# A change to a kernel

A Trainium2 kernel in raw Bass. Each change is traced through the code before it is run; then its result is given, and at the end why.

## The inputs

From the reference program:

~~~python
kernel_name = 'mk_vit_tower_postln_d1_tok_img768_r4_3446f7'
~~~

The reference program's inputs, by name, type and shape:

~~~text
x: float32 [64, 3, 128, 128]
L0_tok_patch_w: float32 [192, 3, 16, 16]
L0_tok_patch_b: float32 [192]
L0_tok_ln_g: float32 [192]
L0_tok_ln_b: float32 [192]
L0_tok_qkv_w: float32 [192, 576]
L0_tok_qkv_b: float32 [576]
L0_tok_proj_w: float32 [192, 192]
L0_tok_proj_b: float32 [192]
L0_tok_ff1_w: float32 [192, 768]
L0_tok_ff1_b: float32 [768]
L0_tok_ff2_w: float32 [768, 192]
L0_tok_ff2_b: float32 [192]
L0_attn_w_qkv: float32 [192, 576]
L0_attn_b_qkv: float32 [576]
L0_attn_w_proj: float32 [192, 192]
L0_attn_b_proj: float32 [192]
L0_ffn_Wg: float32 [3, 192]
L0_ffn_W1: float32 [3, 192, 768]
L0_ffn_b1: float32 [3, 768]
L0_ffn_W2: float32 [3, 768, 192]
L0_ffn_b2: float32 [3, 192]
~~~

## The kernel

This version passes the check below. Parts that the changes do not touch are left out, as marked.

~~~python
from collections import namedtuple
from contextlib import ExitStack
import numpy as np
import concourse.bass as bass
from concourse import mybir
F32 = mybir.dt.float32
F32R = mybir.dt.float32r
BF16 = mybir.dt.bfloat16
F16 = mybir.dt.float16
I32 = mybir.dt.int32
ACT = mybir.ActivationFunctionType
ALU = mybir.AluOpType
AX = mybir.AxisListType
P = 128
IMGS, TOK = 64, 64
D, FF, NH, DH = 192, 768, 12, 16
FA, FB = 128, 64
TILE = 512
NT = IMGS * TOK // TILE
BLK = TILE // P
NC = FF // P
PC = 3 * 16 * 16 // P
EPS = 1e-5
NE = 3
GRP = TILE // TOK
NB = IMGS // GRP + NE - 1
SLOTS = NB * GRP
W_FF = NC * 4 * P
# ... lines 29 to 33 left out
HA = FA // DH
HBN = NH - HA
VW = 2 * DH + 2
# ... lines 37 to 46 stand in the diff
def need(eng, sem, value):
    if isinstance(value, int) and value <= 0:
        return
    eng.wait_ge(sem, value)
def tiles(eng, body, last, peeled=1):
    for t in range(peeled):
        body(t, t % 2)
    pairs = (NT - 1 - peeled) // 2
    with eng.Fori(0, pairs) as i:
        body(2 * i + peeled, peeled % 2)
        body(2 * i + peeled + 1, (peeled + 1) % 2)
    for t in range(peeled + 2 * pairs, last + 1):
        body(t, t % 2)
# ... lines 60 to 75 left out
class Memory:
    def __init__(self, nc, stage, semaphores, at=0):
        self.nc, self.stage, self.semaphores, self.at = nc, stage, semaphores, at
    def sb(self, name, shape, dt):
        size = -(-int(np.prod(shape[1:])) * SIZES[dt] // 32) * 32
        at, self.at = self.at, self.at + size
        assert self.at <= SBUF, (self.stage, name, self.at)
        return self.nc.alloc_sbuf_tensor_at(f"{self.stage}_{name}", shape, dt, offset=BASE + at)
# ... lines 84 to 98 stand in the diff
    xh = m.sb("xh", [P, 2, PC, TILE], F32R)
    xl = m.sb("xl", [P, 2, PC, TILE], F32R)
    wraw = m.sb("wraw", [P, PC * D], F32)
    wh = m.sb("wh", [P, PC * D], F32R)
    wl = m.sb("wl", [P, PC * D], F32R)
    m.at = G
    cst = m.sb("cst", [P, 3, D], F32)
    lnb = m.sb("lnb", [P, D], F32)
    ident = m.sb("ident", [P, P], F32)
    half = m.sb("half", [P, BLK], F32)
# ... lines 109 to 113 left out
    rstd = m.sb("rstd", [P, BLK], F32)
    z = m.sb("z", [P, BLK, D], F32)
    x0 = m.sb("x0", [P, BLK, 2 * P], F32)
    m.at = OUT
# ... lines 118 to 122 left out
    s_wh, s_wl, s_pos, s_half = m.sem("w_hi"), m.sem("w_lo"), m.sem("pos_ready"), m.sem("half_ready")
    s_ld = m.sems("patches_loaded", 2)
    s_first = m.sems("first_patches_loaded", PC // 2)
    s_hi, s_lo, s_emb, s_y = m.sem("patch_hi"), m.sem("patch_lo"), m.sem("embedded"), m.sem("emb_read")
    s_st, s_ag, s_ve, s_rs, s_z, s_x0, s_dup = (m.sem(n) for n in
        ("stats", "aggr", "var_eps", "rstd", "centered", "x0_ready", "x0_dup"))
    s_tr, s_oh, s_ol = m.sem("transposed"), m.sem("out_hi"), m.sem("out_lo")
    s_st_out = stored
    def sync(sp):
        sp.dma_start(wraw[:], w_patch).then_inc(s_w, 16)
        for k in range(PC // 2):
            sp.dma_start(raw[:, 0, 2 * k:2 * k + 2], patches[0][:, 2 * k:2 * k + 2]).then_inc(s_first[k], 16)
        sp.dma_start(cst[:], rows[:, 0:3]).then_inc(s_const, 16)
        sp.dma_start(lnb[:], rows[:, 3]).then_inc(s_const, 16)
        sp.dma_start(ident[:], ident_d).then_inc(s_const, 16)
        def load(t, u):
            split = PC // 2 * (t - 1)
            need(sp, s_lo, split if isinstance(t, int) else sp.snap(split))
            src = patches[t] if isinstance(t, int) else patches[bass.ds(t, 1)].squeeze(0)
            sp.dma_start(raw[:, u], src).then_inc(s_ld[u], 16)
        sp.dma_start(raw[:, 1], patches[1]).then_inc(s_ld[1], 16)
        with sp.Fori(0, 3) as i:
            load(2 * i + 2, 0)
            load(2 * i + 3, 1)
    def gpsimd(pool):
        nc.gpsimd.memset(half[:], -0.5).then_inc(s_half, 1)
        pool.wait_ge(s_half, 1)
        def factor(t):
            pool.wait_ge(s_ve, t + 1)
            need(pool, s_x0, BLK * t)
            nc.gpsimd.tensor_tensor(rstd[:], ve[:], half[:], ALU.pow).then_inc(s_rs, 1)
        def store(t, u):
            pool.wait_ge(s_oh, 2 * t + 2)
            pool.wait_ge(s_ol, 2 * t + 2)
            dst = state_out[:, :, bass.ds(t * TILE, TILE)]
            pool.dma_start(dst, out[:, u].bitcast(F32)).then_inc(s_st_out[u], 16)
        def body(t, u):
            if not (isinstance(t, int) and t == NT):
                factor(t)
            if not (isinstance(t, int) and t == 0):
                store(t - 1, 1 - u)
        tiles(pool, body, NT)
    def scalar(act):
        def split(t, u):
            first = isinstance(t, int) and t == 0
# ... lines 168 to 183 left out
        def body(t, u):
            if not (isinstance(t, int) and t >= NT - 1):
                split(t + 1, 1 - u)
            if not (isinstance(t, int) and t < 2):
                finish(t - 2, u)
            if not (isinstance(t, int) and not 1 <= t <= NT):
                duplicate(t - 1)
            if isinstance(t, int) and t == NT:
                for k in range(following.parts):
                    following.hi(act, k)
# ... lines 194 to 198 left out
    def vector(dve):
# ... lines 200 to 235 left out
        def body(t, u):
            if not (isinstance(t, int) and t >= NT - 1):
                split(t + 1, 1 - u)
            if not (isinstance(t, int) and t == NT):
                normalize(t, u)
            if isinstance(t, int) and t == NT:
                for k in range(following.parts):
                    following.lo(dve, k)
            if not (isinstance(t, int) and t == 0):
                finish(t - 1, 1 - u)
# ... lines 246 to 252 left out
    def tensor(pe):
# ... lines 254 to 267 left out
        def transpose(t, u):
            if isinstance(t, int) and t == 0:
                pe.wait_ge(s_const, 48)
            pe.wait_ge(s_dup, t + 1)
            need(pe, s_oh, 2 * t)
            need(pe, s_ol, 2 * t)
            for k in range(2):
                for b in range(BLK):
                    last = nc.tensor.transpose(tr[:, k, P * b:P * b + P], x0[:, b, P * k:P * k + P], ident[:])
                last.then_inc(s_tr, 1)
        def body(t, u):
            if not (isinstance(t, int) and t == NT - 1):
                embed(t + 1, 1 - u)
            transpose(t, u)
# ... lines 282 to 295 stand in the diff
    out = m.sb("out", [P, 2, 3, TILE], F32R)
    bias = m.sb("bias", [P, NC + 2], F32)
    idraw = m.sb("idraw", [P, 2 * P], F32)
    ident = m.sb("ident", [P, 2, P], F32R)
# ... lines 300 to 303 left out
    s_w = m.sems("w_loaded", NC)
    s_wh, s_wl, s_idl, s_id, s_bias = (m.sem(n) for n in ("w_hi", "w_lo", "ident_loaded", "ident_ready", "bias_loaded"))
    s_ld = m.sems("x_loaded", 2)
    s_hid, s_g, s_gh, s_gl, s_ff2 = (m.sem(n) for n in ("hidden", "gelu", "gelu_hi", "gelu_lo", "second_used"))
    s_oh, s_ol, s_half, s_sum = m.sem("out_hi"), m.sem("out_lo"), m.sem("low_product_out"), m.sem("halves_added")
    s_st = stored
    if operands:
        q, kb, vb = operands
        s_blank, s_zero, s_ones = m.sem("blank"), m.sem("zeroed"), m.sem("ones")
        ZW = 2048
        m.at = FREE
# ... lines 315 to 318 left out
    if experts:
        w_exp, b1, b2, blob1, blob2 = experts
        m.at = FREE
# ... lines 322 to 324 left out
        s_er, s_eh, s_el, s_es, s_eb = (m.sem(n) for n in
            ("expert_loaded", "expert_hi", "expert_lo", "expert_stored", "expert_biases"))
    CH = W_FF // NC
    def chunk(w, f):
        return w[:, CH * f:CH * f + CH]
    def w1(f):
        a, b = slice(CH * f, CH * f + P), slice(CH * f + P, CH * f + 2 * P)
        return wh[:, a], wl[:, a], wh[:, b], wl[:, b]
    def w2(w, f, k):
        at = CH * f + 2 * P + P * k
        return w[:, at:at + P]
    def piece(t, u):
        return (2 * FF, (t - 1) * (W_MOE // 2), (t - 1) * (W1C // 2)) if u else (
            NC * D, (t - 2) * (W_MOE // 2) + 2 * FF, (t - 2) * (W2C // 2))
# ... lines 339 to 347 stand in the diff
        dve.wait_ge(s_wh, f + 1)
# ... lines 349 to 356 stand in the diff
        eng.wait_ge(s_es, 16 * 2 * 2 * NE)
    def zeroed(eng):
        eng.wait_ge(s_zero, 16 * len(spans))
    def sync(sp, following):
        def load(t, u):
# ... lines 362 to 371 stand in the diff
            load(0, 0)
        load(1, 1)
        if experts:
# ... lines 375 to 387 stand in the diff
                for k in range(2 * (t - 2), min(2 * (t - 1), len(spans))):
                    clear(k)
                load(t, t % 2)
            return
        def load_piece(t, u):
            n, at, to = piece(t, u)
            sp.wait_ge(s_el, t)
            sp.dma_start(eraw[:, 0:n], w_exp[:, bass.ds(at, n)]).then_inc(s_er, 16)
# ... lines 396 to 402 left out
        sp.wait_ge(given[0], 16 * NT)
        for t in range(2, NT):
# ... lines 405 to 416 stand in the diff
            if with_piece(t):
                n = piece(t, u)[0]
# ... lines 419 to 422 left out
            pool.wait_ge(s_ol, 2 * t + 2)
            pool.dma_start(state_out[:, :, bass.ds(t * TILE, TILE)], out[:, u].bitcast(F32)).then_inc(s_st[u], 16)
        tiles(pool, store, NT - 1)
        if operands:
            pool.wait_ge(s_zero, 16 * len(spans))
            for par in range(2):
                ones = vb[TOK * par:TOK * par + TOK].rearrange("p a i k h w -> p (a i) k h w")
                nc.gpsimd.memset(ones[:, :, 0::3, :, 2 * DH + par:2 * DH + par + 1], 1.0).then_inc(s_ones, 1)
# ... lines 431 to 439 stand in the diff
            if operands and isinstance(t, int) and t < 2:
                act.wait_ge(given[u], 16 * NT // 2)
            need(act, s_st[u], 8 * (t - u))
            nc.scalar.activation(out[:, u, 0], acc[u][0][:], ACT.Identity, bias=bias[:, NC:NC + 1]).then_inc(s_oh, 1)
            nc.scalar.copy(out[0:FB, u, 2].bitcast(F32), acc[u][1][FB:P]).then_inc(s_half, 1)
# ... lines 445 to 447 left out
        def body(t, u):
# ... lines 449 to 451 left out
            for f in range(NC):
# ... lines 453 to 465 left out
                    nc.scalar.copy(eh[:, 0:n], eraw[:, 0:n]).then_inc(s_eh, 1)
                if isinstance(t, int) and t == NT - 1 and f < following.parts:
# ... lines 468 to 476 stand in the diff
        def finish(t, u):
            dve.wait_ge(s_oh, 2 * t + 1)
            nc.vector.scalar_tensor_tensor(out=out[:, u, 1], in0=acc[u][0][:], scalar=bias[:, NC:NC + 1],
                                           in1=out[:, u, 0].bitcast(F32), op0=ALU.add,
                                           op1=ALU.subtract).then_inc(s_ol, 1)
            dve.wait_ge(s_half, t + 1)
            nc.vector.scalar_tensor_tensor(out=acc[u][1][0:FB], in0=acc[u][1][0:FB], scalar=bias[0:FB, NC + 1:],
                                           in1=out[0:FB, u, 2].bitcast(F32), op0=ALU.add, op1=ALU.add).then_inc(s_sum, 1)
        def finish_rest(t, u):
            dve.wait_ge(s_oh, 2 * t + 2)
            nc.vector.tensor_tensor(out[FB:P, u, 2], acc[u][1][0:FB], out[0:FB, u, 2].bitcast(F32),
                                    ALU.subtract).then_inc(s_ol, 1)
        def body(t, u):
# ... lines 490 to 507 left out
    def tensor(pe):
        def second(t, u, f):
# ... lines 510 to 515 left out
            if f == NC - 1 and isinstance(t, int) and t == 0:
                pe.wait_ge(s_id, 1)
# ... lines 518 to 523 left out
            nc.tensor.matmul(acc[u][0][:], w2(wl, f, 0), h, start=False, stop=False)
# ... lines 525 to 527 left out
        def body(t, u):
            if isinstance(t, int) and t == NT:
                for f in range(LAG):
                    second(t - 1, 1 - u, f + NC - LAG)
                return
            need(pe, s_ld[u], (t - u) * 8 + 16)
            for f in range(NC):
                n = NC * u + f
# ... lines 536 to 541 stand in the diff
                    second(t, u, f - LAG)
                elif not (isinstance(t, int) and t == 0):
# ... lines 544 to 552 stand in the diff
    PLACED = [16 * 16, 16 * 4, 16 * 10]
    LASTS = NT * BLK
# ... lines 555 to 561 stand in the diff
        m.at = FREE
    cols = m.sb("cols", [P, 7], F32)
    idf = m.sb("idf", [P, P], F32)
    idh = m.sb("idh", [P, P], F16)
    idr = m.sb("idr", [P, 2, D if normed else P], F32R)
    neg = m.sb("neg", [P, P], F32R)
    one = m.sb("one", [P, 1], BF16)
    idraw = m.sb("idraw", [P, 2 * (D if normed else P)], F32)[:]
    if normed:
        rows = m.sb("rows", [P, D], F32)
        sel = m.sb("sel", [P, 2], F32)
# ... lines 573 to 577 left out
        half = m.sb("half", [P, 1], F32)
        rstd = m.sb("rstd", [P, 1], F32)
        out = m.sb("out", [P, 2, D], F32)
    else:
        m.at = FREE
# ... lines 583 to 597 stand in the diff
    assert m.at <= OUT
    m.at = OUT
    ot = m.sb("ot", [P, 2, 3, TILE], F32R)
    q, kb, vb = operands
# ... lines 602 to 608 left out
    s_wl, s_wh, s_c0, s_c, s_id = (m.sem(n) for n in ("w_lo", "w_hi", "biases_loaded", "consts_loaded", "ident"))
    s_w = m.sems("w_loaded", 4)
    s_x, s_res0 = m.sems("x_loaded", 2), m.sems("first_res_loaded", 2)
    s_xa, s_res = m.sems("x_loaded_by_act", 2), m.sems("res_loaded_by_act", 2)
    s_one, s_pl, s_pre = m.sem("one"), m.sems("kq_placed", 3), m.sem("preloaded")
    s_qk, s_qkh, s_qkl = m.sem("qk"), m.sem("qk_hi"), m.sem("qk_lo")
    s_v, s_va, s_vr, s_vb2, s_vr2, s_vc, s_vpa, s_vpp = (m.sem(n) for n in
        ("v", "v_first", "v_rest", "v_second", "v_rest2", "v_third", "v_placed_act", "v_placed_pool"))
    s_sc, s_mx, s_sub, s_ex, s_eh, s_el = (m.sem(n) for n in ("scores", "max", "sub", "exp", "e_hi", "e_lo"))
    s_t, s_th, s_tl, s_pv, s_rc, s_nm = (m.sem(n) for n in
        ("e_transposed", "et_hi", "et_lo", "pv", "recip", "normed"))
    s_ot, s_oth, s_otl, s_pj = m.sem("o_transposed"), m.sem("ot_hi"), m.sem("ot_lo"), m.sem("projected")
    s_oh, s_ol = m.sem("out_hi"), m.sem("out_lo")
    s_st = stored
    if normed:
        s_y, s_bs, s_ag, s_ve, s_rt, s_mm, s_half = (m.sem(n) for n in
            ("y", "stats", "aggr", "var_eps", "rstd", "mean", "half"))
        s_me = m.sem("means_out")
    def weights(at):
# ... lines 628 to 637 left out
    def placed(t, j):
        return PLACED[j] * t if j == 2 else PLACED[j] * (t + 1)
# ... lines 640 to 660 left out
        if normed or j not in (0, 3):
# ... lines 662 to 668 left out
    def place_values(copy, t, u, v, i, par, sem):
        src = vt[TOK * i:TOK * i + TOK, v].rearrange("p b t (h c d) -> p (b t) h c d", c=2, d=DH)[:, :, :, par]
        dst = vb[TOK * par:TOK * par + TOK, u, i, 6 * v:6 * v + 6, :, DH * par:DH * par + DH]
        copy(dst, src).then_inc(sem, 1)
    def place_k(eng, u, b, g, r, sem, heads=range(4)):
        for hh in heads:
            for i in range(2):
                at = TOK * i + DH * hh
                eng.dma_start(kb[at:at + DH, u, g, hh].bitcast(F32),
                              ks[r + DH * hh:r + DH * hh + DH, b, i].bitcast(F32)).then_inc(sem, 16)
    def place_q(eng, u, b, g, r, sem):
        for i in range(2):
            to = q[TOK * i:TOK * i + TOK, u, g].rearrange("p k (s n) -> p (k s) n", n=P)[:, :, TOK * i:TOK * i + TOK]
            src = ks[r:r + TOK, b, i].rearrange("p k (s n) -> p (k s) n", n=TOK)
            eng.dma_start(to.bitcast(F32), src.bitcast(F32)).then_inc(sem, 16)
    def load_weights(sp):
        w_d = w_att.rearrange("p (a b) -> p a b", a=2)
        for k in range(WCH):
            sp.dma_start(part(wraw, k), part(w_d, k)).then_inc(s_w[k], 16)
    def weights_hi(act, k):
        act.wait_ge(s_w[k], 16)
        nc.scalar.copy(part(wh, k), part(wraw, k)).then_inc(s_wh, 1)
# ... lines 691 to 701 stand in the diff
        sp.dma_start(idraw, ident_d[0]).then_inc(s_c, 16)
        sp.dma_start(idf[:], ident_d[1]).then_inc(s_c, 16)
        if normed:
            sp.dma_start(rows[:], rows_d).then_inc(s_c, 16)
            sp.dma_start(sel[:], sel_d).then_inc(s_c, 16)
        for k in range(2):
            ff.input_read(sp, k)
            sp.wait_ge(given[k], 16)
            sp.dma_start(x[:, k].bitcast(F32), state_in[:, :, k * TILE:k * TILE + TILE]).then_inc(s_x[k], 16)
        for to, src in preload:
# ... lines 712 to 728 left out
        def body(t, u):
            place_first(t + 1, 1 - u)
            place_rest(t + 1, 1 - u)
        if not normed:
            ff.zeroed(sp)
        made(0, 1)
        place_q(sp, 0, 1, 0, 0, s_pl[1])
        place_q(sp, 0, 1, 1, TOK, s_pl[1])
        place_k(sp, 0, 0, 0, 0, s_pl[0], range(3))
# ... lines 738 to 740 left out
        body(0, 0)
        body(1, 1)
        with sp.Fori(0, 2) as i:
# ... lines 744 to 757 stand in the diff
        def second_rest(t, v):
            pool.wait_ge(s_vb2, 2 * t + v + 1)
            nc.gpsimd.tensor_tensor(vr[:, 1], vr[:, 0], vt[:, v, :, 1], ALU.subtract).then_inc(s_vr2, 1)
# ... lines 761 to 763 left out
        def place_own(n, t, u, v, i):
# ... lines 765 to 768 left out
            place_values(same(i), t, u, v, i, i, s_vpp)
            if i == 1:
                pool.wait_ge(s_vpp, 4 * t + 2 * v + 2)
        def slot(t, u, j):
# ... lines 773 to 780 left out
            if normed and not (isinstance(n, int) and not 3 <= n < LASTS + 3):
                pool.wait_ge(s_ve, n - 2)
                nc.gpsimd.tensor_tensor(rstd[:], ve[:], half[:], ALU.pow).then_inc(s_rt, 1)
# ... lines 784 to 789 left out
            if with_norm:
                pool.wait_ge(s_oh, n - 3)
                pool.dma_start(hidden[bass.ds((n - 4) * P, P), :], out[:, j % 2]).then_inc(s_st[j % 2], 16)
            if j == 0 and out_of(t, j) is not None:
                pool.wait_ge(s_oh, 2 * (t - 1))
                pool.wait_ge(s_ol, 2 * (t - 1))
                pool.dma_start(state_out[:, :, bass.ds((t - 2) * TILE, TILE)], out[:, 0].bitcast(F32)).then_inc(s_st[0], 16)
        second_rest(0, 0)
# ... lines 798 to 807 stand in the diff
            need(act, s_pl[j], placed(t - 1, j))
            if j == 2 and isinstance(t, int) and t == 1:
                act.wait_ge(s_kp, PLACED[2])
            nc.scalar.activation(ks[:, j, :, 0], projected(t, j)[:].rearrange("p (i n) -> p i n", i=2), ACT.Identity, bias=cols[:, j:j + 1]).then_inc(s_qkh, 1)
        def value_first(t, v):
            k = 2 * t + v
            src = pv[:, 0:2 * D].rearrange("p (b d) -> p b d", b=2)
            act.wait_ge(s_v, k + 1)
            need(act, s_vpa, 2 * (k - 1))
            need(act, s_vpp, 2 * (k - 1))
            nc.scalar.copy(vt[:, v, :, 0], src).then_inc(s_va, 1)
        def value_second(t, v):
            act.wait_ge(s_vr, 2 * t + v + 1)
            nc.scalar.copy(vt[:, v, :, 1], vr[:, 0]).then_inc(s_vb2, 1)
        def value_third(t, v):
            act.wait_ge(s_vr2, 2 * t + v + 1)
            nc.scalar.copy(vt[:, v, :, 2], vr[:, 1]).then_inc(s_vc, 1)
# ... lines 825 to 828 left out
        def slot(t, u, j):
# ... lines 830 to 866 left out
            if j == 1 and not (isinstance(t, int) and t >= NT - 2):
# ... lines 868 to 870 left out
                act.dma_start(x[:, u].bitcast(F32), state_in[:, :, bass.ds((t + 2) * TILE, TILE)]).then_inc(s_xa[u], 16)
            if j == 1 and not (isinstance(t, int) and not 2 <= t < NT):
                act.wait_ge(s_pj, (t - 1) * (4 if normed else 2))
# ... lines 874 to 882 left out
        act.wait_ge(s_c, 64 if normed else 32)
        nc.scalar.copy(idr[:].rearrange("p a b -> p (a b)"), idraw).then_inc(s_id, 1)
        nc.scalar.copy(idh[:], idf[:]).then_inc(s_id, 1)
        nc.scalar.mul(neg[:], idf[:], -1.0).then_inc(s_id, 1)
        project(0, 0, 2)
        act.wait_ge(s_qkl, 1)
        place_k(act, 0, 0, 1, TOK, s_pl[0])
        place_k(act, 0, 0, 0, 0, s_pl[0], range(3, 4))
        value_first(0, 0)
        value_second(0, 0)
        value_third(0, 0)
# ... lines 894 to 903 stand in the diff
            if j == 2 and isinstance(t, int) and t == 1:
                dve.wait_ge(s_kp, PLACED[2])
            nc.vector.scalar_tensor_tensor(out=ks[:, j, :, 1], in0=projected(t, j)[:].rearrange("p (i n) -> p i n", i=2),
                                           scalar=cols[:, j:j + 1], in1=ks[:, j, :, 0].bitcast(F32), op0=ALU.add,
                                           op1=ALU.subtract).then_inc(s_qkl, 1)
        def rest(t, v):
# ... lines 910 to 913 left out
            nc.vector.tensor_tensor(vr[:, 0], src, vt[:, v, :, 0], ALU.subtract).then_inc(s_vr, 1)
        def slot(t, u, j):
# ... lines 916 to 918 left out
            if with_norm:
                need(dve, s_oh, c - 1)
                dve.wait_ge(s_pj, c)
                nc.vector.tensor_tensor(y[:], pp[:, 0:D], rows[:], ALU.add).then_inc(s_y, 1)
# ... lines 923 to 979 left out
        for j in range(3):
            project(0, 0, j)
# ... lines 982 to 988 stand in the diff
            dve.wait_ge(s_mm, LASTS)
            nc.vector.tensor_copy(means[:, 0:IMGS], sc[:, SC:SC + IMGS]).then_inc(s_me, 1)
            nc.vector.tensor_copy(means[0:FB, IMGS:2 * IMGS], sc[0:FB, SC + IMGS:SC + 2 * IMGS]).then_inc(s_me, 1)
    def tensor(pe):
        def project(t, u, j):
# ... lines 994 to 998 left out
            first = isinstance(t, int) and t == 0
            need(pe, s_qkl, j - 1 if first else 3 * t + j)
# ... lines 1001 to 1007 left out
        def values(t, u, v):
            need(pe, s_vr, 2 * t + v)
            for b in range(2):
                at = P * (2 * v + b)
                rows_ = tuple(x[:, u, k, at:at + P] for k in range(3))
                last = product_tm(nc, pv[:, D * b:D * b + D], rows_, WV, slice(0, D))
            last.then_inc(s_v, 1)
# ... lines 1015 to 1044 left out
        def slot(t, u, j):
# ... lines 1046 to 1110 left out
        for j in range(3):
            pe.wait_ge(s_wl, 1 if j == 0 else 2)
            project(0, 0, j)
        pe.wait_ge(s_wl, WCH)
        values(0, 0, 0)
        project(1, 1, 0)
        pe.wait_ge(s_id, 3)
        tiles(pe, lambda t, u: [slot(t, u, j) for j in range(BLK)], NT, 2)
# ... lines 1119 to 1125 stand in the diff
    zero = m.sb("zero", [TOK, D], F32)
    s1 = m.sb("s1", [TOK, 32], F32)
# ... lines 1128 to 1131 left out
    row = m.sb("row", [1, 4, SLOTS], F32)
    with ExitStack() as banks:
# ... lines 1134 to 1140 stand in the diff
    prob, onehot = e3[:, 2], e3[:, 5]
    def sync(sp):
# ... lines 1143 to 1149 stand in the diff
        act.wait_ge(s_d, 4)
        nc.scalar.activation(e3[:, 1], e3[:, 0], ACT.Exp).then_inc(s_e, 1)
    def vector(dve):
        steps = [0]
        def step(ins):
            ins.then_inc(s_d, 1)
            steps[0] += 1
            dve.wait_ge(s_d, steps[0])
        v = nc.vector
        att.preloaded(dve)
        step(v.memset(ones[:], 1.0))
        step(v.memset(zero[:], 0.0))
        dve.wait_ge(s_p, 1)
        step(v.tensor_reduce(s1[:, 0:1], ps[0:IMGS, 0:NE], AX.X, ALU.max))
        step(v.tensor_scalar(e3[:, 0], ps[0:IMGS, 0:NE], s1[:, 0:1], None, ALU.subtract))
        dve.wait_ge(s_e, 1)
# ... lines 1166 to 1204 left out
    def tensor(pe):
        att.means_done(pe)
        att.preloaded(pe)
        nc.tensor.matmul(ps[0:IMGS, 0:NE], means[:, 0:IMGS], wg[:, 0], start=True, stop=False)
        nc.tensor.matmul(ps[0:IMGS, 0:NE], means[0:FB, IMGS:2 * IMGS], wg[0:FB, 1], start=False, stop=True).then_inc(s_p, 1)
        pe.wait_ge(s_d, 14)
        nc.tensor.matmul(ps[:, P:P + NE], ones[:], onehot, start=True, stop=True)
        nc.tensor.matmul(ps[0:IMGS, 2 * P:2 * P + NE], before, onehot, start=True, stop=True).then_inc(s_p, 1)
        pe.wait_ge(s_d, 25)
        nc.tensor.matmul(pr[0:1, 0:SLOTS], image, pm[:, 0], start=True, stop=True)
        nc.tensor.matmul(pr[0:1, P:P + SLOTS], ones[:, 0:1], pm[:, 0], start=True, stop=True)
        nc.tensor.matmul(pr[:, 2 * P:2 * P + SLOTS], ones[:], pm[:, 1], start=True, stop=True).then_inc(s_p, 1)
    return Stage(sync, None, scalar, vector, tensor), listed
def moe_stage(nc, sems, stored, given, listed, warm, hidden, lists, weights, first, second, ident_d, out_d):
    UN = 4
    HB, RING = 2, 2 * NC
    m = Memory(nc, "mo", sems, OPERANDS)
    gh = m.sb("gh", [P, RING, TILE], F32R)
    gl = m.sb("gl", [P, RING, TILE], F32R)
# ... lines 1224 to 1230 stand in the diff
    wc = m.sb("wc", [P, BLK], F32)
    ya = m.sb("ya", [P, D], F32)
# ... lines 1233 to 1238 left out
    rstd = m.sb("rstd", [P, BLK], F32)
    out = m.sb("out", [P, 2, BLK, D], F32)
    assert m.at <= OUT
    m.at = SMALL
    idf = m.sb("idf", [P, P], F32)
    half = m.sb("half", [P, BLK], F32)
    with ExitStack() as banks:
# ... lines 1246 to 1260 stand in the diff
        with eng.Fori(0, (NB - 2) // UN) as i:
            for d in range(UN):
                body(UN * i + 1 + d, (1 + d) % UN)
        for b in range(UN * ((NB - 2) // UN) + 1, NB + 1):
            body(b, b % UN)
# ... lines 1266 to 1275 left out
    def load_image(eng, b, r, s):
        rows = entry(eng, GRP * b + s, IMGS * TOK)
        if s == 0:
            need(eng, s_o, BLK * (b - 2) if not isinstance(b, int) or b > 3 else 0)
        eng.dma_start(xt[TOK * (s % 2):TOK * (s % 2) + TOK, r, s // 2, 0:D],
                      hidden[bass.ds(rows, TOK), :]).then_inc(s_x[r], 16)
    def store_image(eng, p, u, j, i, sem):
        rows = entry(eng, SLOTS + GRP * p + 2 * j + i, (IMGS + SLOTS - 1) * TOK)
# ... lines 1284 to 1286 left out
    def sync(sp):
        sp.dma_start(idf[:], ident_d).then_inc(s_id, 16)
        def load(b, r):
            for s in range(GRP):
                load_image(sp, b, r, s)
            load1(b, r)
# ... lines 1293 to 1302 left out
        def body(b, r):
            if not final(b):
                load(b + 1, (r + 1) % UN)
            if not ended(b):
                load2(b, r)
# ... lines 1308 to 1318 left out
    def gpsimd(pool):
        listed(pool)
        nc.gpsimd.memset(half[:], -0.5).then_inc(s_half, 1)
        pool.wait_ge(s_half, 1)
        def body(b, r):
            if not started(b):
                return
            p, u = b - 1, (r - 1) % 2
            for k, at in enumerate(pairs(b)):
                pool.wait_ge(s_ve, p + 1 + k)
                nc.gpsimd.tensor_tensor(rstd[:, at], ve[:, at], half[:, at], ALU.pow).then_inc(s_rt, 1)
            if not final(b):
                for j in range(BLK):
                    for i in range(2):
                        store_image(pool, p, u, j, i, s_st[u])
        blocks(pool, body)
        for u in range(2):
            pool.wait_ge(s_st[u], 16 * GRP * (NB - 2) // 2)
    def scalar(act):
# ... lines 1338 to 1347 left out
        def body(b, r):
            u = r % 2
            if ended(b):
                return
            need(act, s_w1[u], 8 * (b - u) + 16)
            for f in range(NC):
                n = NC * u + f
                k = NC * b + f
                act.wait_ge(s_hid, k + 1)
                need(act, s_gl, k - 3)
                nc.scalar.activation(g[:, n % 4], hid[n % HB][:], ACT.Gelu,
                                     bias=w1[:, u, 4 * FF + f:4 * FF + f + 1].bitcast(F32)).then_inc(s_g, 1)
                act.wait_ge(s_g, k + 1)
                if f == 0:
                    need(act, s_acc, BLK * (b - 1))
                nc.scalar.copy(gh[:, n], g[:, n % 4]).then_inc(s_gh, 1)
                if f == NC // 2 and not final(b):
                    duplicate(b + 1, (r + 1) % UN)
            if not final(b):
                ready(b + 1, (r + 1) % UN)
# ... lines 1368 to 1380 left out
    def vector(dve):
# ... lines 1382 to 1388 left out
        def finish(b, r):
# ... lines 1390 to 1393 left out
            parts = pairs(NB if last else b)
# ... lines 1395 to 1424 left out
        def body(b, r):
            u = r % 2
            if not ended(b):
                for f in range(NC):
                    n = NC * u + f
                    k = NC * b + f
                    if f == 0:
                        need(dve, s_acc, BLK * (b - 1))
                    dve.wait_ge(s_gh, k + 1)
                    nc.vector.tensor_tensor(gl[:, n], g[:, n % 4], gh[:, n].bitcast(F32), ALU.subtract).then_inc(s_gl, 1)
            if not final(b):
                ready(b + 1, (r + 1) % UN)
            if started(b):
                finish(b - 1, (r - 1) % UN)
# ... lines 1439 to 1442 left out
    def tensor(pe):
# ... lines 1444 to 1466 left out
        def body(b, r):
            u = r % 2
            if not ended(b):
                need(pe, s_w1[u], 8 * (b - u) + 16)
                pe.wait_ge(s_xl, 2 * b + 2)
                for f in range(NC):
                    n = NC * u + f
                    need(pe, s_g, NC * b + f + 1 - HB)
                    product_fm(nc, hid[n % HB][:], W1(u), slice(P * f, P * f + P),
                               (xs[:, u, 0], xs[:, u, 1], xs[:, u, 2])).then_inc(s_hid, 1)
            if not final(b):
                transpose(b + 1, (r + 1) % UN)
            if started(b):
                second_product(b - 1, (r - 1) % UN)
# ... lines 1481 to 1495 left out
def lay_out(**a):
# ... lines 1497 to 1505 left out
    out["ident"] = np.concatenate([eye, np.tile(np.eye(FB, dtype=np.float32), (2, 2))], 1)
# ... lines 1507 to 1527 left out
    sel = np.zeros((P, 2), np.float32)
# ... lines 1529 to 1541 left out
    out["b2_exp"] = np.broadcast_to(a["L0_ffn_b2"][:, None], (NE, P, D))
    return {k: np.ascontiguousarray(v) for k, v in out.items()}
def build(nc, arrays, debug=False):
    ins = {k: nc.dram_tensor(k, v.shape, mybir.dt.from_np(v.dtype), kind="ExternalInput").ap() for k, v in arrays.items()}
    kind = "ExternalOutput" if debug else "Internal"
    T = IMGS * TOK
    x0, y, x2, x3 = (nc.dram_tensor(n, (P, 3, T), F32, kind=kind).ap() for n in ("x0", "y", "x2", "x3"))
    h = nc.dram_tensor("h", (T + TOK, D), F32, kind=kind).ap()
    idf = ins["ident"][:, 0:P]
    first = nc.dram_tensor("expert_first", (P, NE * W1C), F32, kind="Internal").ap()
    second = nc.dram_tensor("expert_second", (P, NE * W2C), F32, kind="Internal").ap()
# ... lines 1553 to 1560 stand in the diff
    wg = m.sb("gate", [P, 2, NE], F32)
    consts = m.sb("routing", [P, 3 * P + SLOTS], F32)
    warm = m.sb("warm", [P, 1], F32)
    assert m.at <= OPERANDS
    m.at = OPERANDS
    q = m.sb("q", [P, 2, 3, 2, TILE], F32R)
    kb = m.sb("kb", [P, 2, 3, 4, 2, 2 * P], F32R)
# ... lines 1568 to 1644 stand in the diff
            moe.tensor(pe)
    return ["x0", "y", "x2", "x3", "h", "out"] if debug else ["out"]
# ... lines 1647 to 1654 left out
~~~

## The check

Each version is built for the chip and then run in the instruction-level simulator with its race detector on. The run must end, and the outputs must be finite and agree with the reference within bounds. A version can fail by a data race, a semaphore race, a deadlock, NaN or inf, wrong values, a read of memory that it has not written, or a refusal by the build. The simulator fills memory that was never written with NaN and refuses most reads of bytes that still belong to an earlier tile.

## Change 1, to the kernel above

~~~diff
--- before.py
+++ after.py
@@ -37,10 +37,10 @@
 BASE, SBUF = 16512, 212832
 OPERANDS = 3456
 X = OPERANDS + 93312
-W_RAW = X + 12288
-W_HI = W_RAW + 12288
-W_LO = W_HI + 12288
-G = W_LO + 12288
+W_ATT = X + 12288
+W_A = W_ATT + 12288
+W_B = W_A + 12288
+G = W_B + 12288
 OUT = G + 8192 + 2 * 12288
 SMALL = OUT + 12288
 FREE = SMALL + 2080
@@ -84,15 +84,16 @@
     def ps(self, banks, name, shape, dt=F32):
         return banks.enter_context(self.nc.psum_tensor(f"{self.stage}_{name}", shape, dt))
     def sem(self, name):
-        self.semaphores.append(self.nc.alloc_semaphore(f"{self.stage}_{name}"))
-        return self.semaphores[-1]
+        if name not in self.semaphores:
+            self.semaphores[name] = self.nc.alloc_semaphore(f"{self.stage}_{name}")
+        return self.semaphores[name]
     def sems(self, name, n):
         return [self.sem(f"{name}{i}") for i in range(n)]
 SIZES = {F32: 4, F32R: 4, I32: 4, BF16: 2, F16: 2}
 Stage = namedtuple("Stage", "sync gpsimd scalar vector tensor")
 Weights = namedtuple("Weights", "parts load hi lo")
-Routed = namedtuple("Routed", "means_done preloaded")
-Given = namedtuple("Given", "weights_read input_read pieces_stored zeroed")
+Given = namedtuple("Given", "input_read pieces_stored zeroed")
+Before = namedtuple("Before", "operands_placed input_read values_placed out_read means_done preloaded")
 def patch_stage(nc, sems, stored, patches, w_patch, rows, ident_d, state_out, following, warm):
     m = Memory(nc, "pe", sems, OPERANDS)
     raw = m.sb("raw", [P, 2, PC, TILE], F32)
@@ -282,14 +283,17 @@
         embed(0, 0)
         tiles(pe, body, NT - 1)
     return Stage(sync, gpsimd, scalar, vector, tensor)
-def ff_stage(nc, sems, stored, given, warm, name, state_in, state_out, w_ff, b_ff, ident_d, residual, operands=None, experts=None):
+def ff_stage(nc, sems, stored, given, warm, name, state_in, state_out, w_ff, b_ff, ident_d, residual, operands=None, experts=None, before=None,
+             cleared=None, clear=None):
     LAG, HB = 3, 4
     RING = 6
     m = Memory(nc, name, sems, X)
     x = m.sb("x", [P, 2, 3, TILE], F32R)
+    m.at = W_A
     wraw = m.sb("wraw", [P, W_FF], F32)
+    m.at = W_A
+    wl = m.sb("wl", [P, W_FF], F32R)
     wh = m.sb("wh", [P, W_FF], F32R)
-    wl = m.sb("wl", [P, W_FF], F32R)
     g = m.sb("g", [P, HB, TILE], F32)
     gh = m.sb("gh", [P, RING, TILE], F32R)
     gl = m.sb("gl", [P, RING, TILE], F32R)
@@ -339,9 +343,14 @@
     def with_piece(t):
         return experts and not (isinstance(t, int) and not 1 <= t <= 2 * NE)
     def load_weights(sp):
+        if before:
+            sp.wait_ge(cleared, 1)
+            before.operands_placed(sp)
         for f in range(NC):
             sp.dma_start(chunk(wraw, f), chunk(w_ff, f)).then_inc(s_w[f], 16)
     def weights_hi(act, f):
+        if f == 0 and before:
+            before.values_placed(act)
         act.wait_ge(s_w[f], 16)
         nc.scalar.copy(chunk(wh, f), chunk(wraw, f)).then_inc(s_wh, 1)
     def weights_lo(dve, f):
@@ -349,8 +358,6 @@
         for w, a, b in ((wl, 0, 3 * P), (wh, 3 * P + FB, CH)):
             at = slice(CH * f + a, CH * f + b)
             nc.vector.tensor_tensor(w[:, at], wraw[:, at], wh[:, at].bitcast(F32), ALU.subtract).then_inc(s_wl, 1)
-    def weights_read(eng):
-        eng.wait_ge(s_wl, 2 * NC)
     def input_read(eng, k):
         eng.wait_ge(s_ff2, NC * (NT - 1 + k))
     def pieces_stored(eng):
@@ -362,10 +369,11 @@
             need(sp, s_ff2, NC * (t - 1))
             stores, each = (t // 2 + 1, given[t % 2]) if len(given) == 2 else (t + 1, given[0])
             sp.wait_ge(each, 16 * stores)
+            if before and isinstance(t, int) and t < 2:
+                before.input_read(sp, t)
             sp.dma_start(x[:, u].bitcast(F32), state_in[:, :, bass.ds(t * TILE, TILE)]).then_inc(s_ld[u], 16)
         if experts:
             load(0, 0)
-            load_weights(sp)
         sp.dma_start(bias[:], b_ff).then_inc(s_bias, 16)
         sp.dma_start(idraw[:], ident_d).then_inc(s_idl, 16)
         if operands:
@@ -375,13 +383,12 @@
             for e in range(NE):
                 sp.dma_start(blob1[:, W1C * e + 4 * FF:W1C * e + W1C], b1[e]).then_inc(s_eb, 16)
                 sp.dma_start(blob2[:, W2C * e + 2 * NC * D:W2C * e + W2C], b2[e]).then_inc(s_eb, 16)
-        sp.wait_ge(s_wl, 2 * NC)
-        following.load(sp)
         def clear(k):
             w, at = spans[k]
             n = min(ZW, w.shape[1] - at)
             sp.dma_start(w[:, at:at + n], blank[:, 0:n]).then_inc(s_zero, 16)
         if operands:
+            following.load(sp)
             sp.wait_ge(s_blank, 1)
             sp.wait_ge(s_hid, 1)
             for t in range(2, NT):
@@ -405,12 +412,18 @@
             load_piece(t - 1, (t - 1) % 2)
             load(t, t % 2)
             store_piece(t - 1, (t - 1) % 2)
+            if t == 2:
+                sp.wait_ge(cleared, 2)
+                following.load(sp)
         sp.wait_ge(s_es, 16 * 2 * 2 * NE)
         sp.wait_ge(s_eb, 16 * 2 * NE)
     def gpsimd(pool):
         if operands:
             nc.gpsimd.memset(blank[:], 0.0).then_inc(s_blank, 1)
         if experts:
+            pool.wait_ge(s_gl, 1)
+            pool.wait_ge(s_ld[1], 16)
+            clear(pool)
             nc.gpsimd.memset(el[0:1, 0:1].bitcast(F32), 0.0).then_inc(s_el, 1)
             pool.wait_ge(s_el, 1)
         def store(t, u):
@@ -431,9 +444,6 @@
             pool.wait_ge(s_ones, 2)
     def scalar(act, following):
         nc.scalar.activation(warm[:], warm[:], ACT.Gelu_apprx_tanh)
-        if experts:
-            for f in range(NC):
-                weights_hi(act, f)
         act.wait_ge(s_bias, 16)
         def finish(t, u):
             act.wait_ge(s_ff2, NC * t + NC)
@@ -468,9 +478,6 @@
                     following.hi(act, f)
         tiles(act, body, NT, 3 if operands else 1)
     def vector(dve, following):
-        if experts:
-            for f in range(NC):
-                weights_lo(dve, f)
         dve.wait_ge(s_idl, 16)
         dve.wait_ge(s_bias, 16)
         nc.vector.tensor_copy(ident[:].rearrange("p k c -> p (k c)"), idraw[:]).then_inc(s_id, 1)
@@ -536,6 +543,8 @@
                 need(pe, s_g, NC * t + f + 1 - HB)
                 if isinstance(t, int) and t == 0:
                     pe.wait_ge(s_wl, 2 * f + 2)
+                if before and f == 0 and isinstance(t, int) and t == 0:
+                    before.out_read(pe)
                 product_fm(nc, hid[n % HB][:], w1(f), slice(0, P),
                            (x[:, u, 0], x[:, u, 1], x[:, u, 2])).then_inc(s_hid, 1)
                 if f >= LAG:
@@ -544,9 +553,9 @@
                     second(t - 1, 1 - u, f + NC - LAG)
         tiles(pe, body, NT)
     return (Stage(sync, gpsimd, scalar, vector, tensor), Weights(NC, load_weights, weights_hi, weights_lo),
-            Given(weights_read, input_read, pieces_stored, zeroed))
+            Given(input_read, pieces_stored, zeroed))
 def att_stage(nc, sems, stored, s_kp, name, given, res_given, ff, state_in, state_res, w_att, cols_d, ident_d, state_out=None,
-              rows_d=None, sel_d=None, hidden=None, means=None, operands=None, preload=(), warm=None):
+              rows_d=None, sel_d=None, hidden=None, means=None, operands=None, preload=(), warm=None, clear=None):
     normed = state_out is None
     WP = D if normed else 2 * P
     WQ = 3 * P + D
@@ -555,7 +564,7 @@
     m = Memory(nc, name, sems, X)
     x = m.sb("x", [P, 2, 3, TILE], F32R)
     wraw = m.sb("wraw", [P, 2, WQ + WP], F32)
-    m.at = W_RAW
+    m.at = W_ATT
     wl = m.sb("wl", [P, 2, WQ + WP], F32R)
     if normed:
         wh = m.sb("wh", [P, 2, WQ + WP], F32R)
@@ -583,15 +592,17 @@
         out = m.sb("out", [P, 1, 3, TILE], F32R)
         m.at = FREE + 8192
         wh = m.sb("wh", [P, 2, WQ + WP], F32R)
-    m.at = W_HI
+    m.at = W_A
+    ks = m.sb("ks", [P, 3, 2, 2, 2 * P], F32R)
+    vt = m.sb("vt", [P, 2, 2, 3, D], BF16)
+    vr = m.sb("vr", [P, 2, 2, D], F32)
+    assert m.at <= G
+    m.at = G
     ee = m.sb("ee", [P, 2, SC], F32)
     eh = m.sb("eh", [P, 2, SC], F16)
     el = m.sb("el", [P, 2, SC], F16)
     et = m.sb("et", [P, 2, 2, SC], F16)
     res = m.sb("res", [P, 2, 3, TILE], F32R)
-    ks = m.sb("ks", [P, 3, 2, 2, 2 * P], F32R)
-    vt = m.sb("vt", [P, 2, 2, 3, D], BF16)
-    vr = m.sb("vr", [P, 2, 2, D], F32)
     mx = m.sb("mx", [P, NH], F32R)
     rs = m.sb("rs", [P, NH], F32)
     o = m.sb("o", [P, D], F32)
@@ -691,11 +702,20 @@
     def weights_lo(dve, k):
         dve.wait_ge(s_wh, k + 1)
         nc.vector.tensor_tensor(part(wl, k), part(wraw, k), part(wh, k).bitcast(F32), ALU.subtract).then_inc(s_wl, 1)
+    def operands_placed(eng):
+        for j in range(3):
+            eng.wait_ge(s_pl[j], placed(NT - 1, j))
+    def input_read(eng, k):
+        eng.wait_ge(s_v, 2 * (NT - 1 + k))
+    def values_placed(eng):
+        eng.wait_ge(s_vpp, 4 * NT)
+    def out_read(eng):
+        eng.wait_ge(s_ol, 2 * NT)
     def means_done(eng):
         eng.wait_ge(s_me, 2)
     def preloaded(eng):
         eng.wait_ge(s_pre, 16 * len(preload))
-    def sync(sp):
+    def sync(sp, following=None):
         if normed:
             ff.pieces_stored(sp)
         sp.dma_start(cols[:], cols_d).then_inc(s_c0, 16)
@@ -744,14 +764,16 @@
             body(2 * i + 2, 0)
             body(2 * i + 3, 1)
         body(6, 0)
+        if following:
+            following.load(sp)
     def gpsimd(pool):
         if normed:
             ff.pieces_stored(pool)
         nc.gpsimd.memset(one[:], 1.0).then_inc(s_one, 1)
         pool.wait_ge(s_one, 1)
         pool.wait_ge(s_qkl, 3)
+        place_q(pool, 0, 2, 2, TOK, s_kp)
         place_k(pool, 0, 2, 2, 0, s_kp)
-        place_q(pool, 0, 2, 2, TOK, s_kp)
         if normed:
             nc.gpsimd.memset(half[:], -0.5).then_inc(s_half, 1)
             pool.wait_ge(s_half, 1)
@@ -798,10 +820,15 @@
         await_values(pool, 0, 0)
         for i in range(2):
             place_own(None, 0, 0, 0, i)
-        tiles(pool, lambda t, u: [slot(t, u, j) for j in range(BLK)], NT, 2)
+        def body(t, u):
+            for j in range(BLK):
+                slot(t, u, j)
+                if clear and j == 0 and isinstance(t, int) and t == 1:
+                    clear(pool)
+        tiles(pool, body, NT, 2)
         if not normed:
             slot(NT + 1, (NT + 1) % 2, 0)
-    def scalar(act):
+    def scalar(act, following=None):
         act.wait_ge(s_c0, 16)
         def project(t, u, j):
             act.wait_ge(s_qk, 3 * t + j + 1)
@@ -894,10 +921,16 @@
         place_other(0, 0, 0)
         project(1, 1, 0)
         nc.scalar.activation(warm[:], warm[:], ACT.Exp)
-        tiles(act, lambda t, u: [slot(t, u, j) for j in range(BLK)], NT, 2)
+        def body(t, u):
+            for j in range(BLK):
+                slot(t, u, j)
+                if following and isinstance(t, int) and t == NT and j < following.parts // 2:
+                    following.hi(act, 2 * j)
+                    following.hi(act, 2 * j + 1)
+        tiles(act, body, NT, 2)
         if not normed:
             slot(NT + 1, (NT + 1) % 2, 0)
-    def vector(dve):
+    def vector(dve, following=None):
         def project(t, u, j):
             dve.wait_ge(s_qkh, 3 * t + j + 1)
             need(dve, s_pl[j], placed(t - 1, j))
@@ -982,7 +1015,13 @@
         rest(0, 0)
         project(1, 1, 0)
         dve.wait_ge(s_c, 64 if normed else 32)
-        tiles(dve, lambda t, u: [slot(t, u, j) for j in range(BLK)], NT, 2)
+        def body(t, u):
+            for j in range(BLK):
+                slot(t, u, j)
+                if following and isinstance(t, int) and t == NT and j < following.parts // 2:
+                    following.lo(dve, 2 * j)
+                    following.lo(dve, 2 * j + 1)
+        tiles(dve, body, NT, 2)
         if not normed:
             slot(NT + 1, (NT + 1) % 2, 0)
         if normed:
@@ -1119,7 +1158,7 @@
         if normed:
             image_means(LASTS + 4, 0)
     return (Stage(sync, gpsimd, scalar, vector, tensor), Weights(WCH, load_weights, weights_hi, weights_lo),
-            Routed(means_done, preloaded) if normed else None)
+            Before(operands_placed, input_read, values_placed, out_read, means_done if normed else None, preloaded))
 def route_stage(nc, sems, att, means, wg, C, hidden, lists, weights):
     m = Memory(nc, "ro", sems, FREE + 10240)
     ones = m.sb("ones", [TOK, P], F32)
@@ -1134,7 +1173,7 @@
         m.ps(banks, "others", [P, 6, TILE])
         ps = m.ps(banks, "ps", [P, TILE])
         pr = m.ps(banks, "pr", [P, TILE])
-    s_d, s_p, s_e, s_z = m.sem("dve_step"), m.sem("product"), m.sem("exp"), m.sem("zeros_stored")
+    s_d, s_p, s_e, s_z = m.sem("dve_step"), m.sem("product"), m.sem("pos_ready"), m.sem("zeros_stored")
     before, image = C[0:IMGS, 0:IMGS], C[0:IMGS, IMGS:IMGS + 1]
     thresholds = C[:, P:P + 8]
     slots = C[:, 3 * P:3 * P + SLOTS]
@@ -1143,7 +1182,7 @@
         sp.wait_ge(s_d, 2)
         sp.dma_start(hidden[IMGS * TOK:], zero[:]).then_inc(s_z, 16)
     def listed(eng):
-        eng.wait_ge(s_d, STEPS)
+        eng.wait_ge(s_d, STEPS - 2)
         eng.wait_ge(s_z, 16)
     STEPS = 35
     def scalar(act):
@@ -1224,7 +1263,7 @@
     w1 = m.sb("w1", [P, 2, W1C], F32R)
     xt = m.sb("xt", [P, UN, BLK, 2 * P], F32)
     assert m.at <= X
-    m.at = W_HI
+    m.at = W_A
     xs = m.sb("xs", [P, 2, 3, TILE], F32R)
     w2 = m.sb("w2", [P, 2, W2C], F32R)
     g = m.sb("g", [P, 4, TILE], F32)
@@ -1246,15 +1285,15 @@
         tr = m.ps(banks, "tr", [P, 2, TILE])
         hid = [m.ps(banks, f"hid{i}", [P, TILE]) for i in range(HB)]
         acc = [m.ps(banks, f"acc{i}", [P, TILE]) for i in range(BLK)]
-    s_id, s_half, s_end = m.sem("ident"), m.sem("half"), m.sem("last_rows_stored")
+    s_id, s_half, s_end = m.sem("ident"), m.sem("half_ready"), m.sem("last_rows_stored")
     s_enda = m.sem("last_rows_stored_by_act")
     s_x = m.sems("x_loaded", UN)
     s_w1, s_w2 = m.sems("w1_loaded", 2), m.sems("w2_loaded", 2)
-    s_dup, s_tr, s_xh, s_xl = m.sem("x_dup"), m.sem("transposed"), m.sem("x_hi"), m.sem("x_lo")
+    s_dup, s_tr, s_xh, s_xl = m.sem("x0_dup"), m.sem("transposed"), m.sem("out_hi"), m.sem("out_lo")
     s_hid, s_g, s_gh, s_gl, s_acc = (m.sem(n) for n in ("hidden", "gelu", "gelu_hi", "gelu_lo", "summed"))
-    s_yc = m.sem("corrected")
+    s_yc = m.sem("centered")
     s_wc, s_ya, s_yb, s_bs, s_ag, s_ve, s_rt, s_o = (m.sem(n) for n in
-        ("weight", "biased", "added", "stats", "aggr", "var_eps", "rstd", "out_ready"))
+        ("emb_read", "biased", "added", "stats", "aggr", "var_eps", "rstd", "x0_ready"))
     s_st = stored
     def blocks(eng, body):
         body(0, 0)
@@ -1553,8 +1592,9 @@
     out = nc.dram_tensor("out", ((IMGS + SLOTS) * TOK, D), F32, kind="ExternalOutput").ap()
     stored = [[nc.alloc_semaphore(f"stored{k}{i}") for i in range(2)] for k in range(6)]
     placed = [nc.alloc_semaphore(f"placed{k}") for k in range(2)]
-    first_half, second_half = [], []
-    m = Memory(nc, "all", first_half)
+    cleared = nc.alloc_semaphore("cleared")
+    of_rows, of_ff, of_att = {}, {}, {}
+    m = Memory(nc, "all", {})
     means = m.sb("means", [P, 2 * IMGS], F32)
     lists = m.sb("lists", [1, 2 * SLOTS + NB], I32)
     weights = m.sb("weights", [P, SLOTS // 2], F32)
@@ -1568,77 +1608,69 @@
     vb = m.sb("vb", [P, 2, 2, BLK * 3, HP, VW], BF16)
     assert m.at <= X
     operands = (q, kb, vb)
-    def clear(semaphores):
-        nc.all_engine_barrier()
-        nc.clear_and_free_semaphores(semaphores)
-        nc.all_engine_barrier()
-    ff1, w_ff1, from_ff1 = ff_stage(nc, first_half, stored[1], stored[0], warm, "ff1", x0, y, ins["w_ff"], ins["b_ff"], ins["ident_ff"],
-                                    False, operands=operands)
-    patch = patch_stage(nc, first_half, stored[0], ins["patches"], ins["w_patch"], ins["rows"], idf, x0, w_ff1, warm)
-    at1, w_at1, _ = att_stage(nc, first_half, stored[2], placed[0], "at1", stored[1], stored[0], from_ff1, y, x0, ins["w_att1"],
-                              ins["c_att1"], (ins["ident"], idf), state_out=x2, operands=operands, warm=warm)
+    def clear(semaphores, pool):
+        numbers = [each.num for each in semaphores]
+        assert sorted(numbers) == list(range(min(numbers), max(numbers) + 1))
+        pool.sem_clear(range(min(numbers), max(numbers) + 1)).then_inc(cleared, 1)
+    ff1, w_ff1, from_ff1 = ff_stage(nc, of_ff, stored[1], stored[0], warm, "ff1", x0, y, ins["w_ff"], ins["b_ff"],
+                                    ins["ident_ff"], False, operands=operands)
+    patch = patch_stage(nc, of_rows, stored[0], ins["patches"], ins["w_patch"], ins["rows"], idf, x0, w_ff1, warm)
+    of_first = list(of_ff.values()) + list(of_rows.values())
+    at1, w_at1, from_at1 = att_stage(nc, of_att, stored[2], placed[0], "at1", stored[1], stored[0], from_ff1, y, x0,
+                                     ins["w_att1"], ins["c_att1"], (ins["ident"], idf), state_out=x2, operands=operands,
+                                     warm=warm, clear=lambda pool: clear(of_first, pool))
+    of_at1 = list(of_att.values())
+    ff2, w_ff2, from_ff2 = ff_stage(nc, of_ff, stored[3], stored[2][0:1], warm, "ff2", x2, x3, ins["w_ff"], ins["b_ff"],
+                                    ins["ident_ff"], True, experts=(ins["w_exp"], ins["b1_exp"], ins["b2_exp"], first, second),
+                                    before=from_at1, cleared=cleared, clear=lambda pool: clear(of_at1, pool))
+    at2, w_at2, from_at2 = att_stage(nc, of_att, stored[4], placed[1], "at2", stored[3], stored[3], from_ff2, x3, x3,
+                                     ins["w_att2"], ins["c_att2"], (ins["ident_tm"], idf), rows_d=ins["b_out2"],
+                                     sel_d=ins["sel"], hidden=h, means=means, operands=operands,
+                                     preload=((wg, ins["wg"]), (consts, ins["route_consts"])), warm=warm)
+    route, listed = route_stage(nc, of_rows, from_at2, means, wg, consts, h, lists, weights)
+    moe = moe_stage(nc, of_rows, stored[5], stored[4], listed, warm, h, lists, weights, first, second, idf, out)
     with nc.Block() as block:
         @block.sync
         def _(sp):
             patch.sync(sp)
             w_ff1.load(sp)
             ff1.sync(sp, w_at1)
-            at1.sync(sp)
-        @block.gpsimd
-        def _(pool):
-            patch.gpsimd(pool)
-            ff1.gpsimd(pool)
-            at1.gpsimd(pool)
-        @block.scalar
-        def _(act):
-            patch.scalar(act)
-            ff1.scalar(act, w_at1)
-            at1.scalar(act)
-        @block.vector
-        def _(dve):
-            patch.vector(dve)
-            ff1.vector(dve, w_at1)
-            at1.vector(dve)
-        @block.tensor
-        def _(pe):
-            patch.tensor(pe)
-            ff1.tensor(pe)
-            at1.tensor(pe)
-    clear(first_half)
-    ff2, _, from_ff2 = ff_stage(nc, second_half, stored[3], stored[2][0:1], warm, "ff2", x2, x3, ins["w_ff"], ins["b_ff"], ins["ident_ff"],
-                                True, experts=(ins["w_exp"], ins["b1_exp"], ins["b2_exp"], first, second))
-    at2, w_at2, from_at2 = att_stage(nc, second_half, stored[4], placed[1], "at2", stored[3], stored[3], from_ff2, x3, x3,
-                                     ins["w_att2"], ins["c_att2"], (ins["ident_tm"], idf), rows_d=ins["b_out2"],
-                                     sel_d=ins["sel"], hidden=h, means=means, operands=operands,
-                                     preload=((wg, ins["wg"]), (consts, ins["route_consts"])), warm=warm)
-    route, listed = route_stage(nc, second_half, from_at2, means, wg, consts, h, lists, weights)
-    moe = moe_stage(nc, second_half, stored[5], stored[4], listed, warm, h, lists, weights, first, second, idf, out)
-    with nc.Block() as block:
-        @block.sync
-        def _(sp):
+            at1.sync(sp, w_ff2)
             ff2.sync(sp, w_at2)
             at2.sync(sp)
             route.sync(sp)
             moe.sync(sp)
         @block.gpsimd
         def _(pool):
+            patch.gpsimd(pool)
+            ff1.gpsimd(pool)
+            at1.gpsimd(pool)
             ff2.gpsimd(pool)
             at2.gpsimd(pool)
             moe.gpsimd(pool)
         @block.scalar
         def _(act):
+            patch.scalar(act)
+            ff1.scalar(act, w_at1)
+            at1.scalar(act, w_ff2)
             ff2.scalar(act, w_at2)
             at2.scalar(act)
             route.scalar(act)
             moe.scalar(act)
         @block.vector
         def _(dve):
+            patch.vector(dve)
+            ff1.vector(dve, w_at1)
+            at1.vector(dve, w_ff2)
             ff2.vector(dve, w_at2)
             at2.vector(dve)
             route.vector(dve)
             moe.vector(dve)
         @block.tensor
         def _(pe):
+            patch.tensor(pe)
+            ff1.tensor(pe)
+            at1.tensor(pe)
             ff2.tensor(pe)
             at2.tensor(pe)
             route.tensor(pe)
~~~

### Trace

1. Hunks in order.
 - W_RAW/W_HI/W_LO become W_ATT/W_A/W_B at the same offsets.
 - `sem` looks names up in a dict, and Given/Before are redefined.
 - ff: `wraw` and `wl` share W_A, `wh` is at W_B, and ff2 gains waits and a clear. `weights_read` is gone, and so is the `s_wl` wait before `following.load`.
 - att: `ks`, `vt`, `vr` move to W_A, and `ee..o` to G. There are new wait helpers, and ff2 weights are prepared at t == NT.
 - Pool swaps `place_q`/`place_k` and clears at t == 1.
 - route: one semaphore renamed, and `listed` waits STEPS - 2. moe: names renamed.
 - build: the barriers go, and one block runs all stages.

2. Space, ff. x takes 2*3*512*4 = 12288, which ends at W_ATT. W_FF = 6*512 = 3072 words = 12288 bytes, so wl fills W_A, wh fills W_B, and g starts at G. g 8192 + gh 12288 + gl 12288 = 32768 ends at OUT, as before.

3. Space, att. ks is 3*2*2*256*4 = 12288, vt 4608 and vr 3072, together 19968 against 24576. SC's definition is left out; 768 (12 heads by 64) gives ee 6144, eh 3072, el 3072, et 6144, res 12288, mx 64, rs 64, o 768 = 31616 against 32768. In W_ATT, at1 has wl 6656 and constants 32+512+256+1024+512+32+1024 = 3392, so 10048. at2 has 6144 + 6144 = 12288. Both fit.

4. Does wl over wraw corrupt weights? `tensor_tensor(w[:, at], wraw[:, at], wh[:, at]...)` uses one `at`, so each word is read and replaced in place. `weights_lo` waits for s_wh f+1, so ACT has read that chunk. PE waits for s_wl 2f+2. The unread columns 384..512 of wl keep raw data, and `w2(wl, f, 0)` ends at 384. The removed s_wl wait protected at1's load over ff1's wraw; that load now lands in W_ATT, which ff no longer uses.

5. ff1 to at1. ks/vt now cover ff1's wl/wh. ACT's last `finish` waits s_ff2 >= 48, after every weight read, and writes ks only after that. res at G+18432 covers gh/gl. SP's loop ends with `ff.input_read(sp, 1)`, 6*8 = 48, so PE has finished both. The first res load's exact line is left out, but its place follows that loop.

6. at1 to ff2 weights. SP loads wraw over ks. `operands_placed` waits s_pl[0] >= 256*8, s_pl[1] >= 64*8, s_pl[2] >= 160*7. Tile 0 of j=2 is counted in s_kp, which ACT awaits at t = 1 before writing again. All DMA reads of ks have landed. wh goes over vt/vr: ACT waits s_vpp >= 32; Pool adds four per tile over eight tiles. ACT's own placements come earlier in its queue, and ACT's wait for `s_ex` in tile 7's last slot, on an exp issued after them, covers them.

7. Can this wait cycle? SP reaches `following.load` after `body(6, 0)`, which places tile 7. ACT at t = 8 runs hi(0..5) in j = 0,1,2 and needs only the weight DMAs and Pool's tile 7 placements. Those need value copies from earlier slots. No printed line depends back on hi(f).

8. PSUM and x. PE in ff2 waits `s_ol >= 2*NT` before its first hid matmul, so DVE has finished the last at1 accumulator and ACT's hi part precedes it. x[0] waits s_v 14, x[1] waits 16, after tile 6 and tile 7 values. The projection order inside slots is left out; the prologue projects a tile before its values, so PE order covers it.

9. First clear. Pool at (t=1, j=0) clears ff1 and patch semaphores. Does any engine still wait on one? SP calls `ff.input_read` and `ff.zeroed` before placing tile 0, and tile 1's j=1 projection needs those placements. Pool's slot waits are left out, but its work there follows tile 1's j=2 data in PE order. ff2's first user is SP, held by `wait_ge(cleared, 1)`; ACT, DVE and PE follow from its DMAs.

10. Second clear. Pool waits s_gl >= 1, which proves DVE, ACT (gelu) and PE (hid) are in ff2, and s_ld[1] >= 16, which proves SP passed its s_v 16 wait. Pool itself is past at1. Increments: s_pl, s_vpp and s_ol were waited to their finals by engines in that chain. at2's first use, `following.load` at t == 2, waits cleared 2. The clear needs nothing SP does after load(1,1), so no deadlock. The memset of `el` over at1's wh region follows the same s_gl proof.

11. Numbers and names. ff1's dict is allocated first, then patch's, contiguous if the allocator counts up; then at1's. Route keeps dve_step, product, pos_ready, zeros_stored; moe's names differ from these and from each other, and patch's counts were cleared. The total is roughly 15+30+25+59+21 = 150, below 256; how many the builder reserves is not shown.

12. `listed` waits 33 of 35. Which buffers do steps 34 and 35 write? Those lines are left out. After product 3, rows 0 of `pr` feed `lists` and the 128-partition part feeds `weights` [P, SLOTS // 2], whose even/odd halves would naturally take two final copies. The engines addressing through `entry` need only lists, and DVE could order weights itself. This is not proved by printed lines; a list write there would be a race.

13. The swapped placements both count in s_kp and write q and kb separately; only the total 160 is awaited.

14. The riskiest memory access is ff2's weight load over ks, closed by `eng.wait_ge(s_pl[j], placed(NT - 1, j))`. The second clear is closed by s_gl and s_ld[1]. The remaining doubts are the unseen last two route steps and the semaphore budget. The forecast is a pass, with a race at `lists` as the main alternative.

Verdict before the run: it passes the check (chance of passing: 69 in 100).

### Result

The version passed the check. It also gave the right result on a Trainium2 chip.

## Why change 1 passed

A near version failed with a semaphore race:

~~~text
SemaphoreRace: Pool (I-2381) clears semaphore 190:at1_v from 16 to 0 and is not ordered after SP (I-523)'s wait for it >= 16, which this update can make false again: on hardware the wait may pass before that, after it, or never.
~~~

From that version to this one:

~~~diff
--- before.py
+++ after.py
@@ -423,4 +423,5 @@
         if experts:
             pool.wait_ge(s_gl, 1)
+            pool.wait_ge(s_ld[1], 16)
             clear(pool)
             nc.gpsimd.memset(el[0:1, 0:1].bitcast(F32), 0.0).then_inc(s_el, 1)
~~~

The easiest place to break was the second clear, where Pool resets `of_at1` while ff2 has already begun. SP's ff2 `load(1, 1)` calls `before.input_read(sp, 1)`, which waits `s_v >= 2*(NT - 1 + 1) = 16` and then issues the x[:, 1] DMA with `.then_inc(s_ld[u], 16)`. `pool.wait_ge(s_gl, 1)` does not cover that wait. The first gelu low part belongs to tile 0, whose x half needs only `load(0, 0)` and its wait for 14.

The near version lacks `pool.wait_ge(s_ld[1], 16)`. Its message names the pair: Pool clears `at1_v` from 16 to 0, unordered after SP's wait for `>= 16`. With the line present, `s_ld[1]` reaches 16 only by the DMA that SP issues after that wait. `s_ld[1]` starts from 0 for ff2, because Pool's first clear covers ff1's semaphores.

The deciding rule comes from the message: a clear must be ordered after every wait that it can make false again. PE's `before.out_read(pe)`, ACT's `before.values_placed(act)` and SP's `before.operands_placed(sp)` stand before the work that leads to `s_gl`, so those at1 waits come before the clear.

The trace in hindsight. The forecast was right. Step 10 decided it: `s_ld[1] >= 16` proves that SP passed its `s_v` 16 wait, the exact pair in the near version's message. The recounts agree: 19968 and 31616 bytes, 10048 and 12288 in W_ATT, 48 for `s_ff2`, 160 for `s_kp`, and 32 for `s_vpp`.

Steps 5, 8, 9 and 12 rested on left-out lines. Step 3 took SC as 768, and step 10 placed `el` without its allocation. Step 11 guessed the semaphore budget and the allocator's order. The result settles the budget and contiguity doubts, since the build and its assert passed. It also settles the `STEPS - 2` doubt for the simulator: no race at `lists` was reported.

To carry over. When barriers give way to a semaphore clear inside one running block, list every engine's last wait on each cleared semaphore. For each, find a signal that the waiting engine issues after that wait and that the clearing engine awaits, directly or through other engines; a signal from the next stage's first tile does not cover a wait made for its second tile unless it depends on something issued after that wait.
